# Hand-synchronised five-engine kernel for the max-aggregation layer plus masked attention layer: a three-stage software pipeline over 32 groups of four batches, with split-fp16 products

A Trainium2 kernel in raw Bass, reviewed for correctness before it was run.

## The reference

~~~python
import numpy as np
import jax
import jax.numpy as jnp
def _softmax(x, axis=-1):
    return jax.nn.softmax(x, axis=axis)
def _gelu(x):
    return jax.nn.gelu(x, approximate=True)
def _silu(x):
    return jax.nn.silu(x)
def _sigmoid(x):
    return jax.nn.sigmoid(x)
def _layernorm(x, axis=-1, eps=1e-05):
    m = jnp.mean(x, axis=axis, keepdims=True)
    v = jnp.var(x, axis=axis, keepdims=True)
    return (x - m) / jnp.sqrt(v + eps)
def _scatter_add(tgt, idx, src, axis=0):
    return tgt.at[idx].add(src)
def _segment_sum(src, seg, n):
    return jax.ops.segment_sum(src, seg, n)
kernel_name = 'mk_adj_preln_d2_adj_r2_bc7299'
def setup_inputs(seed: int=0):
    np.random.seed(seed)
    _w = jnp.asarray
    def _rec_inputs():
        import jax
        import jax.numpy as jnp
        _gk = jax.random.key(seed)
        x = -0.001547 + 1.001 * jax.random.normal(jax.random.fold_in(_gk, 1), (128, 128, 256), jnp.float32)
        _w = (1.0 + jnp.arange(128, dtype=jnp.float32)) ** (-0.5)
        _w = _w / _w.mean()
        _pij = jnp.clip(0.0625 * _w[:, None] * _w[None, :], 0.0, 1.0)
        _a = jax.random.uniform(jax.random.fold_in(_gk, 2), (128, 128)) < _pij
        _a = jnp.logical_or(_a, jnp.swapaxes(_a, -1, -2))
        _a = jnp.logical_or(_a, jnp.eye(128, dtype=bool))
        _af = _a.astype(jnp.float32)
        _af = _af * jax.random.uniform(jax.random.fold_in(_gk, 3), (128, 128), jnp.float32, 0.05, 0.237401)
        adj = _af
        return (x, adj)
    x, adj = _rec_inputs()
    def _L0_gnn_setup():
        import jax, jax.numpy as jnp
        import numpy as np
        key = jax.random.key(seed)
        k1, k2, k3, k4 = jax.random.split(key, 4)
        B, D, N = (4, 128, 256)
        scale = 1.0 / np.sqrt(2 * D)
        x = jax.random.normal(k1, (B, D, N), dtype=jnp.float32)
        W1 = jax.random.normal(k2, (D, D), dtype=jnp.float32) * scale
        W2 = jax.random.normal(k3, (D, D), dtype=jnp.float32) * scale
        b = jax.random.normal(k4, (D,), dtype=jnp.float32) * scale
        return {'x': x, 'W1': W1, 'W2': W2, 'b': b}
    _L0_gnn_all = _L0_gnn_setup()
    _L0_gnn_in = {k: v for k, v in _L0_gnn_all.items() if k in ('b',)}
    del _L0_gnn_all
    def _L1_gnn_setup():
        import jax, jax.numpy as jnp
        import numpy as np
        B, N, D, H = (16, 1025, 256, 8)
        LN_EPS = 1e-05
        def _make_mask(key, n):
            n_proto = n - 1
            adj = jax.random.bernoulli(key, 0.03, (n_proto, n_proto)).astype(jnp.float32)
            adj = jnp.clip(adj + adj.T + jnp.eye(n_proto, dtype=jnp.float32), 0.0, 1.0)
            mask = jnp.zeros((n, n), dtype=jnp.float32)
            mask = mask.at[0, :].set(1.0).at[:, 0].set(1.0)
            mask = mask.at[1:, 1:].set(adj)
            return mask
        key = jax.random.key(seed)
        ks = jax.random.split(key, 7)
        s = 1.0 / np.sqrt(D)
        return {'x': jax.random.normal(ks[0], (B, N, D), dtype=jnp.float32), 'w_qkv': jax.random.uniform(ks[1], (D, 3 * D), dtype=jnp.float32, minval=-s, maxval=s), 'w_proj': jax.random.uniform(ks[2], (D, D), dtype=jnp.float32, minval=-s, maxval=s), 'b_proj': jnp.zeros((D,), dtype=jnp.float32), 'ln_gamma': jnp.ones((D,), dtype=jnp.float32), 'ln_beta': jnp.zeros((D,), dtype=jnp.float32), 'attn_mask': _make_mask(ks[3], N)}
    _L1_gnn_all = _L1_gnn_setup()
    _L1_gnn_in = {k: v for k, v in _L1_gnn_all.items() if k in ('w_qkv', 'w_proj', 'b_proj', 'ln_gamma', 'ln_beta')}
    del _L1_gnn_all
    return {'x': x, 'adj': adj, 'L0_gnn_b': _L0_gnn_in['b'], 'L1_gnn_w_qkv': _L1_gnn_in['w_qkv'], 'L1_gnn_w_proj': _L1_gnn_in['w_proj'], 'L1_gnn_b_proj': _L1_gnn_in['b_proj'], 'L1_gnn_ln_gamma': _L1_gnn_in['ln_gamma'], 'L1_gnn_ln_beta': _L1_gnn_in['ln_beta']}
def reference(x, adj, L0_gnn_b, L1_gnn_w_qkv, L1_gnn_w_proj, L1_gnn_b_proj, L1_gnn_ln_gamma, L1_gnn_ln_beta):
    import jax
    import jax.numpy as jnp
    def _L0_gnn_ref(x, W1, W2, b):
        import jax, jax.numpy as jnp
        import numpy as np
        A = jnp.einsum('od,bdn->bon', W1, x)
        C = jnp.einsum('od,bdn->bon', W2, x) + b[None, :, None]
        pre = A[:, :, None, :] + (C - A)[:, :, :, None]
        out = jnp.max(jax.nn.relu(pre), axis=-1)
        return out
    def _L1_gnn_ref(x, w_qkv, w_proj, b_proj, ln_gamma, ln_beta, attn_mask):
        import jax, jax.numpy as jnp
        import numpy as np
        B, N, D, H = (16, 1025, 256, 8)
        LN_EPS = 1e-05
        def _make_mask(key, n):
            n_proto = n - 1
            adj = jax.random.bernoulli(key, 0.03, (n_proto, n_proto)).astype(jnp.float32)
            adj = jnp.clip(adj + adj.T + jnp.eye(n_proto, dtype=jnp.float32), 0.0, 1.0)
            mask = jnp.zeros((n, n), dtype=jnp.float32)
            mask = mask.at[0, :].set(1.0).at[:, 0].set(1.0)
            mask = mask.at[1:, 1:].set(adj)
            return mask
        b, n, d = x.shape
        hd = d // H
        scale = hd ** (-0.5)
        qkv = (x @ w_qkv).reshape(b, n, 3, H, hd).transpose(2, 0, 3, 1, 4)
        q, k, v = (qkv[0], qkv[1], qkv[2])
        attn = jnp.einsum('bhnd,bhmd->bhnm', q, k) * scale
        attn = jnp.where(attn_mask[None, None] == 0, -jnp.inf, attn)
        attn = jax.nn.softmax(attn, axis=-1)
        o = jnp.einsum('bhnm,bhmd->bhnd', attn, v).transpose(0, 2, 1, 3).reshape(b, n, d)
        o = o @ w_proj + b_proj
        mu = jnp.mean(o, axis=-1, keepdims=True)
        var = jnp.mean(jnp.square(o - mu), axis=-1, keepdims=True)
        ln = (o - mu) * jax.lax.rsqrt(var + LN_EPS) * ln_gamma + ln_beta
        return o + ln
    h = jnp.maximum(_layernorm(x, axis=-1), 0.0)
    x = x + _L0_gnn_ref(h, adj, adj, L0_gnn_b)
    h = jnp.maximum(_layernorm(x, axis=-1), 0.0)
    x = x + _L1_gnn_ref(h, L1_gnn_w_qkv, L1_gnn_w_proj, L1_gnn_b_proj, L1_gnn_ln_gamma, L1_gnn_ln_beta, adj)
    return x
_drawn_inputs = setup_inputs
def setup_inputs(seed=0):
    import zlib
    import numpy as np
    out = dict(_drawn_inputs(seed))
    spreads = {'L1_gnn_b_proj': (0.0, 0.1), 'L1_gnn_ln_gamma': (1.0, 0.2), 'L1_gnn_ln_beta': (0.0, 0.1)}
    factors = {}
    for name, (base, spread) in spreads.items():
        noise = np.random.default_rng([zlib.crc32(name.encode()), seed]).standard_normal(out[name].shape)
        drawn = base * np.exp(spread * noise) if base else spread * noise
        out[name] = jnp.asarray(drawn.astype(out[name].dtype))
    for name, factor in factors.items():
        out[name] = (out[name] * factor).astype(out[name].dtype)
    return out
~~~

## The kernel

A first version; none has passed the check yet.

The kernel fuses both layers. The first layer reduces to one number per node and batch, so the layer norm of `x` serves both layers. Each step works on four batches: projections for step t, attention scores, softmax and values for t-1, output projection and second norm for t-2. Products that feed the scores use fp16 high and low parts, and the row maximum enters the transposed scores as two extra contraction rows. Every engine runs its own `Fori` with monotone semaphores, and all eight PSUM banks are in use.

~~~python
from contextlib import ExitStack
import numpy as np
import concourse.bass as bass
from concourse import mybir
B, N, D = 128, 128, 256
H, HD = 8, 32
G = 4
STEPS = B // G
P = 128
DC = D // P
HC = P // HD
UNITS = G * DC
STACK = 3 * HD
ROWS = STACK + 2
WS = 16.0
MS = 32.0
MASKED = -1e30
SCALE = float(HD) ** -0.5 / (WS * WS)
EPS = 1e-5
SC_SLOTS = 3
P_SLOTS = 4
PAIRS = 4 * DC * G * N
DMAS = 3 * H
def build(nc, x, adj, bias0, w_qkv, w_proj, b_proj, gamma, beta, out):
    F32, F16, BF16 = mybir.dt.float32, mybir.dt.float16, mybir.dt.bfloat16
    ALU, ACT, AX = mybir.AluOpType, mybir.ActivationFunctionType, mybir.AxisListType
    with ExitStack() as ctx:
        def sb(name, shape, dt=F32):
            return ctx.enter_context(nc.sbuf_tensor(name, shape, dt))
        def ps(name, shape, dt=F32):
            return ctx.enter_context(nc.psum_tensor(name, shape, dt))
        def sem(name):
            return ctx.enter_context(nc.semaphore(name))
        adj_sb = sb("adj_sb", [P, N])
        w_sb = sb("w_sb", [P, DC, 3 * D])
        wp_sb = sb("wp_sb", [P, DC, D])
        gamma_sb = sb("gamma_sb", [P, D])
        beta_sb = sb("beta_sb", [P, D])
        bproj_sb = sb("bproj_sb", [P, D])
        bproj_r1 = sb("bproj_r1", [P, D])
        bproj_r2 = sb("bproj_r2", [P, D])
        bias0_sb = sb("bias0_sb", [P, 1])
        w_hi = sb("w_hi", [P, DC, 3 * D], F16)
        w_lo = sb("w_lo", [P, DC, 3 * D], F16)
        adjT_hi = sb("adjT_hi", [P, N], F16)
        adjT_lo = sb("adjT_lo", [P, N], F16)
        mask_q = sb("mask_q", [P, HC, N], BF16)
        mask_k = sb("mask_k", [P, HC, N], BF16)
        bp_parts = sb("bp_parts", [P, 3, D], F16)
        bp_rows = sb("bp_rows", [P, D], F16)
        ones16 = sb("ones16", [P, P], F16)
        identf = sb("identf", [P, P])
        ident16 = sb("ident16", [P, P], F16)
        identb = sb("identb", [P, P], BF16)
        sel_sum = sb("sel_sum", [P, UNITS, HD])
        sel_row = sb("sel_row", [P, UNITS, HC, HD])
        mhalf = sb("mhalf", [P, G])
        x_sb = sb("x_sb", [P, 2, G, D])
        y_sb = sb("y_sb", [P, 2, G, D])
        st1 = sb("st1", [P, G, 6])
        mv1 = sb("mv1", [P, G, 2])
        negm1 = sb("negm1", [P, G])
        ve1 = sb("ve1", [P, G])
        rstd1 = sb("rstd1", [P, G])
        z_sb = sb("z_sb", [P, G, D])
        h_hi = sb("h_hi", [P, G, D], F16)
        h_lo = sb("h_lo", [P, G, D], F16)
        hT = sb("hT", [P, 2, DC, G, N], F16)
        amax = sb("amax", [P, G])
        l0 = sb("l0", [P, 2, G])
        v_sb = sb("v_sb", [P, 2, G, D])
        pairs = sb("pairs", [P, 2, DC, 2, G * N], F16)
        stack = sb("stack", [P, 2, 2, H, G, N], F16)
        smax = sb("smax", [P, H, G])
        crow = sb("crow", [H * G, 2, N], F16)
        p_sb = sb("p_sb", [P, P_SLOTS, HC, N])
        pv_sb = sb("pv_sb", [P, G, DC, N])
        rsum = sb("rsum", [P, N])
        oT = sb("oT", [P, G, DC, N])
        o_sb = sb("o_sb", [P, G, D])
        st2 = sb("st2", [P, G, 6])
        mv2 = sb("mv2", [P, G, 2])
        ve2 = sb("ve2", [P, G])
        rstd2 = sb("rstd2", [P, G])
        negm2 = sb("negm2", [P, G])
        nb2 = sb("nb2", [P, G])
        t_sb = sb("t_sb", [P, G, D])
        sc_ps = [ps(f"sc_ps{i}", [P, HC, N]) for i in range(SC_SLOTS)]
        a_ps = [ps(f"a_ps{i}", [P, G * N]) for i in range(2)]
        sum_ps = ps("sum_ps", [P, 4, N])
        pv_ps = ps("pv_ps", [P, 2, DC, N])
        ro_ps = ps("ro_ps", [P, 2, D])
        c_load = sem("c_load")
        pool_const = sem("pool_const")
        act_const = sem("act_const")
        dve_const = sem("dve_const")
        adjT_ps = sem("adjT_ps")
        x_loaded = sem("x_loaded")
        stats1 = sem("stats1")
        mv1_ready = sem("mv1_ready")
        norm1 = sem("norm1")
        z_ready = sem("z_ready")
        hhi_ready = sem("hhi_ready")
        hlo_ready = sem("hlo_ready")
        hT_psum = sem("hT_psum")
        hT_ready = sem("hT_ready")
        a_psum = sem("a_psum")
        amax_ready = sem("amax_ready")
        l0_ready = sem("l0_ready")
        v_psum = sem("v_psum")
        v_ready = sem("v_ready")
        qk_psum = sem("qk_psum")
        qkhi_ready = sem("qkhi_ready")
        qklo_ready = sem("qklo_ready")
        stacked = sem("stacked")
        s_psum = sem("s_psum")
        smax_ready = sem("smax_ready")
        maxT_psum = sem("maxT_psum")
        chi_ready = sem("chi_ready")
        clo_ready = sem("clo_ready")
        crow_in = sem("crow_in")
        st_psum = sem("st_psum")
        p_ready = sem("p_ready")
        pv_psum = sem("pv_psum")
        pv_ready = sem("pv_ready")
        rsum_ready = sem("rsum_ready")
        r_psum = sem("r_psum")
        oT_ready = sem("oT_ready")
        o_psum = sem("o_psum")
        o_ready = sem("o_ready")
        stats2 = sem("stats2")
        mv2_ready = sem("mv2_ready")
        norm2 = sem("norm2")
        t_ready = sem("t_ready")
        y_init = sem("y_init")
        y_beta = sem("y_beta")
        y_o = sem("y_o")
        tg_ready = sem("tg_ready")
        y_ready = sem("y_ready")
        stored = sem("stored")
        pool_zero = sem("pool_zero")
        xg = x.rearrange("(g b) n d -> g n b d", b=G)
        og = out.rearrange("(g b) n d -> g n b d", b=G)
        def wait(eng, s, value):
            if not isinstance(value, int) or value > 0:
                eng.wait_ge(s, value)
        def pipeline(eng, step):
            step(0, 0, True, False, False, True)
            step(1, 1, True, True, False, True)
            with eng.Fori(2, STEPS - 2, 2) as t:
                step(t, 0, True, True, True, True)
                step(t + 1, 1, True, True, True, True)
            step(STEPS - 2, 0, True, True, True, True)
            step(STEPS - 1, 1, True, True, True, False)
            step(STEPS, 0, False, True, True, False)
            step(STEPS + 1, 1, False, False, True, False)
        block = ctx.enter_context(nc.Block())
        @block.sync
        def _(sp):
            nc.sync.dma_start(x_sb[:, 0], xg[0]).then_inc(x_loaded, 16)
            nc.sync.dma_start(adj_sb[:], adj).then_inc(c_load, 16)
            nc.sync.dma_start(w_sb[:], w_qkv.rearrange("(c p) n -> p c n", p=P)).then_inc(c_load, 16)
            nc.sync.dma_start(wp_sb[:], w_proj.rearrange("(c p) n -> p c n", p=P)).then_inc(c_load, 16)
            nc.sync.dma_start(bias0_sb[:], bias0.rearrange("(p o) -> p o", o=1)).then_inc(c_load, 16)
            for vec, dst in ((gamma, gamma_sb), (beta, beta_sb), (b_proj, bproj_sb)):
                nc.sync.dma_start(dst[:], vec.rearrange("(o d) -> o d", o=1).to_broadcast([P, D])).then_inc(c_load, 16)
            def step(t, par, a, bc, d, prep):
                if prep:
                    wait(sp, y_init, 4 * t)
                    nc.sync.dma_start(x_sb[:, 1 - par], xg[t + 1]).then_inc(x_loaded, 16)
                if bc:
                    for part, done in enumerate((chi_ready, clo_ready)):
                        sp.wait_ge(done, t)
                        row = stack[STACK + part:STACK + part + 1, 1 - par, 0].rearrange("p h b n -> p (h b) n")
                        nc.sync.dma_start(row, crow[:, part]).then_inc(crow_in, 16)
                if a:
                    for j in range(DC):
                        wait(sp, qkhi_ready, 4 * t + 2 * j + 2)
                        wait(sp, qklo_ready, 4 * t + 2 * j + 2)
                        if j == 0:
                            wait(sp, st_psum, UNITS * (t - 1))
                        for i in range(HC):
                            head = slice(HD * i, HD * (i + 1))
                            high = bass.AP(pairs[:].tensor, HD * i * PAIRS + 2 * j * G * N,
                                           [[PAIRS, HD], [(2 * DC + 1) * G * N, 2], [1, G * N]])
                            for blk, src in enumerate((high, pairs[head, 0, j], pairs[head, 1, j])):
                                dst = stack[blk * HD:(blk + 1) * HD, par, :, HC * j + i]
                                nc.sync.dma_start(dst.rearrange("p s b n -> p s (b n)"), src).then_inc(stacked, 16)
                if d:
                    sp.wait_ge(y_ready, 4 * (t - 1))
                    nc.sync.dma_start(og[t - 2], y_sb[:, par]).then_inc(stored, 16)
            pipeline(sp, step)
            sp.wait_ge(stored, 16 * STEPS)
        @block.tensor
        def _(pe):
            pe.wait_ge(c_load, 16 * 7)
            pe.wait_ge(pool_const, 1)
            nc.tensor.transpose(sc_ps[0][:, 0, :], adj_sb[:], identf[:]).then_inc(adjT_ps, 1)
            pe.wait_ge(pool_const, 5)
            pe.wait_ge(dve_const, DVE_CONST)
            pe.wait_ge(act_const, ACT_CONST)
            def transpose_h(t, b):
                pe.wait_ge(hhi_ready, 4 * t + b + 1)
                pe.wait_ge(hlo_ready, 4 * t + b + 1)
                if b < 2:
                    wait(pe, v_ready, 2 * t - 1 + b)
                else:
                    pe.wait_ge(hT_ready, 4 * t + b - 1)
                to = a_ps[b % 2][:].bitcast(F16)
                for i, (h, c) in enumerate(((h_hi, 0), (h_hi, 1), (h_lo, 0), (h_lo, 1))):
                    mm = nc.tensor.transpose(to[:, i * N:(i + 1) * N], h[:, b, c * P:(c + 1) * P], ident16[:])
                mm.then_inc(hT_psum, 1)
            def layer0(t, i):
                pe.wait_ge(hT_ready, 4 * t + 3 + i)
                for k, (w, h) in enumerate(((adjT_hi, h_hi), (adjT_hi, h_lo), (adjT_lo, h_hi))):
                    mm = nc.tensor.matmul(a_ps[i][:], w[:], h[:, 2 * i:2 * i + 2].rearrange("p b d -> p (b d)"),
                                          start=(k == 0), stop=(k == 2))
                mm.then_inc(a_psum, 1)
            def project_qk(t, c):
                if c == 0:
                    pe.wait_ge(hT_ready, 4 * t + 4)
                if c < 2:
                    pe.wait_ge(amax_ready, 2 * t + c + 1)
                else:
                    pe.wait_ge(qkhi_ready, 4 * t + c - 1)
                    pe.wait_ge(qklo_ready, 4 * t + c - 1)
                col = (c % 2) * D + (c // 2) * P
                k = 0
                for w, part in ((w_hi, 0), (w_hi, 1), (w_lo, 0)):
                    for dc in range(DC):
                        mm = nc.tensor.matmul(a_ps[c % 2][:], w[:, dc, col:col + P],
                                              hT[:, part, dc].rearrange("p b n -> p (b n)"),
                                              start=(k == 0), stop=(k == 5))
                        k += 1
                mm.then_inc(qk_psum, 1)
            def project_v(t, i):
                pe.wait_ge(qkhi_ready, 4 * t + 3 + i)
                pe.wait_ge(qklo_ready, 4 * t + 3 + i)
                for bb in range(2):
                    k = 0
                    for part, w in ((0, w_hi), (1, w_hi), (0, w_lo)):
                        for dc in range(DC):
                            mm = nc.tensor.matmul(a_ps[i][:, bb * D:(bb + 1) * D], hT[:, part, dc, 2 * i + bb],
                                                  w[:, dc, 2 * D:3 * D], start=(k == 0), stop=(k == 5))
                            k += 1
                mm.then_inc(v_psum, 1)
            def scores(g, par, u):
                b, j = u // DC, u % DC
                if u == 0:
                    pe.wait_ge(stacked, 16 * DMAS * (g + 1))
                if u < SC_SLOTS:
                    wait(pe, p_ready, UNITS * (g - 1) + (8, 6, 7)[u])
                else:
                    pe.wait_ge(smax_ready, UNITS * g + u - SC_SLOTS + 1)
                to = sc_ps[u % SC_SLOTS]
                nc.tensor.matmul(to[:].rearrange("p h n -> p (h n)"), identb[:],
                                 mask_q[:].rearrange("p h n -> p (h n)"), start=True, stop=False, skip_group_check=True)
                for i in range(HC):
                    h = HC * j + i
                    mm = nc.tensor.matmul(to[:, i], stack[0:STACK, par, 0, h, b], stack[0:STACK, par, 1, h, b],
                                          start=False, stop=True, skip_group_check=True)
                mm.then_inc(s_psum, 1)
            def transpose_max(g):
                pe.wait_ge(smax_ready, UNITS * (g + 1))
                wait(pe, rsum_ready, g)
                nc.tensor.transpose(sum_ps[0:H * G, 1, :], smax[:].rearrange("p h b -> p (h b)"),
                                    identf[:]).then_inc(maxT_psum, 1)
            def scores_T(g, par, u):
                b, j = u // DC, u % DC
                if u == 0:
                    pe.wait_ge(crow_in, 32 * (g + 1))
                if u < SC_SLOTS:
                    pe.wait_ge(smax_ready, UNITS * g + 6 + u)
                else:
                    pe.wait_ge(p_ready, UNITS * g + u - SC_SLOTS + 1)
                to = sc_ps[(UNITS + u) % SC_SLOTS]
                nc.tensor.matmul(to[:].rearrange("p h n -> p (h n)"), identb[:],
                                 mask_k[:].rearrange("p h n -> p (h n)"), start=True, stop=False, skip_group_check=True)
                for i in range(HC):
                    h = HC * j + i
                    mm = nc.tensor.matmul(to[:, i], stack[0:ROWS, par, 1, h, b], stack[0:ROWS, par, 0, h, b],
                                          start=False, stop=True, skip_group_check=True)
                mm.then_inc(st_psum, 1)
            def values(g, par, u):
                b, j = u // DC, u % DC
                pe.wait_ge(p_ready, UNITS * g + u + 1)
                if j == 0:
                    if b % 2 == 0:
                        pe.wait_ge(v_ready, 2 * g + b // 2 + 1)
                    wait(pe, pv_ready, G * g + b - 1)
                if u == 0:
                    wait(pe, rsum_ready, g)
                for i in range(HC):
                    h = HC * j + i
                    nc.tensor.matmul(pv_ps[HD * i:HD * (i + 1), b % 2, j], v_sb[:, par, b, HD * h:HD * (h + 1)],
                                     p_sb[:, u % P_SLOTS, i], start=True, stop=True)
                for i in range(HC):
                    mm = nc.tensor.matmul(sum_ps[HD * i:HD * (i + 1), 0], sel_sum[:, u], p_sb[:, u % P_SLOTS, i],
                                          start=(u == 0), stop=(u == UNITS - 1), skip_group_check=True)
                mm.then_inc(pv_psum, 1)
            def spread(g, b):
                if b == 0:
                    pe.wait_ge(rsum_ready, g + 1)
                wait(pe, oT_ready, G * g + b)
                for j in range(DC):
                    mm = nc.tensor.matmul(ro_ps[:, 0, j * N:(j + 1) * N],
                                          sel_row[:, b * DC + j].rearrange("p h d -> p (h d)"), rsum[:],
                                          start=True, stop=True)
                mm.then_inc(r_psum, 1)
            def project_o(g, b):
                pe.wait_ge(oT_ready, G * g + b + 1)
                wait(pe, o_ready, G * g + b)
                nc.tensor.matmul(ro_ps[:, 1], ones16[:], bp_rows[:], start=True, stop=False)
                for j in range(DC):
                    mm = nc.tensor.matmul(ro_ps[:, 1], oT[:, b, j], wp_sb[:, j], start=False, stop=(j == DC - 1))
                mm.then_inc(o_psum, 1)
            ORDER = ("S0 T0 S1 R0 S2 T1 S3 O0 S4 T2 R1 S5 T3 O1 S6 R2 S7 L0 O2 M0 Q0 R3 O3 L1 "
                     "E0 Q1 E1 P0 E2 P1 Q2 E3 P2 E4 P3 Q3 E5 P4 V0 E6 P5 E7 P6 V1 P7").split()
            def step(t, par, a, bc, d, prep):
                for what in ORDER:
                    kind, i = what[0], int(what[1])
                    if kind == "T" and a:
                        transpose_h(t, i)
                    elif kind == "L" and a:
                        layer0(t, i)
                    elif kind == "Q" and a:
                        project_qk(t, i)
                    elif kind == "V" and a:
                        project_v(t, i)
                    elif kind == "S" and bc:
                        scores(t - 1, 1 - par, i)
                    elif kind == "M" and bc:
                        transpose_max(t - 1)
                    elif kind == "E" and bc:
                        scores_T(t - 1, 1 - par, i)
                    elif kind == "P" and bc:
                        values(t - 1, 1 - par, i)
                    elif kind == "R" and d:
                        spread(t - 2, i)
                    elif kind == "O" and d:
                        project_o(t - 2, i)
            pipeline(pe, step)
        @block.scalar
        def _(act):
            act.wait_ge(c_load, 16 * 7)
            nc.scalar.activation(w_hi[:], w_sb[:], ACT.Copy, scale=WS).then_inc(act_const, 1)
            nc.scalar.activation(bp_parts[:, 0], bproj_sb[:], ACT.Copy).then_inc(act_const, 1)
            act.wait_ge(adjT_ps, 1)
            nc.scalar.activation(adjT_hi[:], sc_ps[0][:, 0, :], ACT.Copy, scale=WS).then_inc(act_const, 1)
            def h_high(t, b):
                act.wait_ge(z_ready, G * t + b + 1)
                if b == 0:
                    wait(act, a_psum, 2 * t)
                    wait(act, hT_psum, G * t)
                nc.scalar.activation(h_hi[:, b], z_sb[:, b], ACT.Relu).then_inc(hhi_ready, 1)
            def take_hT(t, b):
                act.wait_ge(hT_psum, G * t + b + 1)
                if b == 0:
                    wait(act, v_psum, 2 * t)
                nc.scalar.activation(hT[:, :, :, b, :],
                                     a_ps[b % 2][:].bitcast(F16)[:, 0:4 * N].rearrange("p (s c n) -> p s c n", s=2, c=DC),
                                     ACT.Copy).then_inc(hT_ready, 1)
            def layer0_numbers(t, par):
                act.wait_ge(amax_ready, 2 * (t + 1))
                nc.scalar.activation(l0[:, par], amax[:], ACT.Relu, bias=bias0_sb[:, 0:1],
                                     scale=1.0 / WS).then_inc(l0_ready, 1)
            def start_y(g, par, b):
                if b == 0:
                    act.wait_ge(l0_ready, g + 1)
                    wait(act, stored, 16 * (g - 1))
                nc.scalar.activation(y_sb[:, par, b], x_sb[:, par, b], ACT.Identity,
                                     bias=l0[:, par, b:b + 1]).then_inc(y_init, 1)
            def take_v(t, par, i):
                act.wait_ge(v_psum, 2 * t + i + 1)
                nc.scalar.activation(v_sb[:, par, 2 * i:2 * i + 2].rearrange("p b d -> p (b d)"), a_ps[i][:],
                                     ACT.Copy).then_inc(v_ready, 1)
            def qk_high(t, c):
                act.wait_ge(qk_psum, 4 * t + c + 1)
                if c == 0:
                    wait(act, stacked, 16 * DMAS * t)
                nc.scalar.activation(pairs[:, c % 2, c // 2, c % 2], a_ps[c % 2][:], ACT.Copy).then_inc(qkhi_ready, 1)
            def max_high(g):
                act.wait_ge(maxT_psum, g + 1)
                wait(act, crow_in, 32 * g)
                nc.scalar.activation(crow[:, 0], sum_ps[0:H * G, 1, :], ACT.Copy, scale=-1.0 / MS).then_inc(chi_ready, 1)
            def exps(g, u):
                act.wait_ge(st_psum, UNITS * g + u + 1)
                wait(act, pv_psum, UNITS * g + u - P_SLOTS + 1)
                nc.scalar.activation(p_sb[:, u % P_SLOTS], sc_ps[(UNITS + u) % SC_SLOTS][:], ACT.Exp,
                                     scale=SCALE).then_inc(p_ready, 1)
            def take_pv(g, b):
                act.wait_ge(pv_psum, UNITS * g + DC * (b + 1))
                if b == 0:
                    wait(act, oT_ready, G * g)
                nc.scalar.activation(pv_sb[:, b], pv_ps[:, b % 2], ACT.Copy).then_inc(pv_ready, 1)
            def take_o(g, b):
                act.wait_ge(o_psum, G * g + b + 1)
                if b == 0:
                    wait(act, y_o, g)
                nc.scalar.activation(o_sb[:, b], ro_ps[:, 1], ACT.Copy).then_inc(o_ready, 1)
            def normalise_o(g, b):
                if b == 0:
                    act.wait_ge(norm2, 4 * (g + 1))
                    wait(act, y_ready, G * g)
                nc.scalar.activation(t_sb[:, b], o_sb[:, b], ACT.Identity, bias=nb2[:, b:b + 1],
                                     scale=rstd2[:, b:b + 1]).then_inc(t_ready, 1)
            ORDER = ("Y0 Y1 T0 Y2 T1 Y3 O0 T2 T3 O1 O2 M0 Q0 O3 L0 "
                     "E0 Q1 E1 E2 Q2 E3 A0 E4 Q3 A1 E5 N0 H0 E6 V0 A2 N1 H1 E7 N2 H2 V1 H3 N3 A3").split()
            def step(t, par, a, bc, d, prep):
                for what in ORDER:
                    kind, i = what[0], int(what[1])
                    if kind == "Y" and bc:
                        start_y(t - 1, 1 - par, i)
                    elif kind == "T" and a:
                        take_hT(t, i)
                    elif kind == "L" and a:
                        layer0_numbers(t, par)
                    elif kind == "Q" and a:
                        qk_high(t, i)
                    elif kind == "V" and a:
                        take_v(t, par, i)
                    elif kind == "M" and bc:
                        max_high(t - 1)
                    elif kind == "E" and bc:
                        exps(t - 1, i)
                    elif kind == "A" and bc:
                        take_pv(t - 1, i)
                    elif kind == "O" and d:
                        take_o(t - 2, i)
                    elif kind == "N" and d:
                        normalise_o(t - 2, i)
                    elif kind == "H" and prep:
                        h_high(t + 1, i)
            for b in range(G):
                h_high(0, b)
            pipeline(act, step)
        @block.vector
        def _(dve):
            nc.vector.memset(mhalf[:], -0.5).then_inc(dve_const, 1)
            nc.vector.memset(ones16[:], 1.0).then_inc(dve_const, 1)
            nc.vector.memset(bp_rows[:], 0.0).then_inc(dve_const, 1)
            for par in range(2):
                nc.vector.memset(stack[STACK:ROWS, par, 1], MS).then_inc(dve_const, 1)
            dve.wait_ge(c_load, 16 * 7)
            for i in range(HC):
                nc.vector.tensor_scalar(mask_q[:, i], adj_sb[:], 0.0, MASKED, ALU.is_equal, ALU.mult).then_inc(dve_const, 1)
            dve.wait_ge(act_const, 3)
            dve.wait_ge(adjT_ps, 1)
            for i in range(HC):
                nc.vector.tensor_scalar(mask_k[:, i], sc_ps[0][:, 0, :], 0.0, MASKED, ALU.is_equal, ALU.mult).then_inc(dve_const, 1)
            nc.vector.scalar_tensor_tensor(adjT_lo[:], sc_ps[0][:, 0, :], WS, adjT_hi[:], ALU.mult, ALU.subtract).then_inc(dve_const, 1)
            nc.vector.scalar_tensor_tensor(w_lo[:], w_sb[:], WS, w_hi[:], ALU.mult, ALU.subtract).then_inc(dve_const, 1)
            nc.vector.tensor_tensor(bproj_r1[:], bproj_sb[:], bp_parts[:, 0], ALU.subtract).then_inc(dve_const, 1)
            dve.wait_ge(dve_const, 16)
            nc.vector.tensor_copy(bp_parts[:, 1], bproj_r1[:]).then_inc(dve_const, 1)
            dve.wait_ge(dve_const, 17)
            nc.vector.tensor_tensor(bproj_r2[:], bproj_r1[:], bp_parts[:, 1], ALU.subtract).then_inc(dve_const, 1)
            dve.wait_ge(dve_const, 18)
            nc.vector.tensor_copy(bp_parts[:, 2], bproj_r2[:]).then_inc(dve_const, 1)
            dve.wait_ge(dve_const, 19)
            for i in range(3):
                nc.vector.tensor_copy(bp_rows[HD * i:HD * i + 1], bp_parts[HD * i:HD * i + 1, i]).then_inc(dve_const, 1)
            def stats_x(t, par):
                dve.wait_ge(x_loaded, 16 * (t + 1))
                wait(dve, mv1_ready, G * t)
                for b in range(G):
                    nc.vector.bn_stats(st1[:, b], x_sb[:, par, b]).then_inc(stats1, 1)
                dve.wait_ge(stats1, G * (t + 1))
                wait(dve, norm1, 3 * t)
                for b in range(G):
                    nc.vector.bn_aggr(mv1[:, b], st1[:, b]).then_inc(mv1_ready, 1)
            def h_low(t, b):
                dve.wait_ge(hhi_ready, G * t + b + 1)
                if b == 0:
                    wait(dve, a_psum, 2 * t)
                nc.vector.scalar_tensor_tensor(h_lo[:, b], z_sb[:, b], 0.0, h_hi[:, b], ALU.max,
                                               ALU.subtract).then_inc(hlo_ready, 1)
            def layer0_max(t, i):
                dve.wait_ge(a_psum, 2 * t + i + 1)
                if i == 0:
                    wait(dve, l0_ready, t)
                nc.vector.tensor_reduce(amax[:, 2 * i:2 * i + 2], a_ps[i][:].rearrange("p (b d) -> p b d", b=2), AX.X,
                                        ALU.max).then_inc(amax_ready, 1)
            def qk_low(t, c):
                dve.wait_ge(qkhi_ready, 4 * t + c + 1)
                if c == 0:
                    wait(dve, stacked, 16 * DMAS * t)
                nc.vector.tensor_tensor(pairs[:, 1 - c % 2, c // 2, c % 2], a_ps[c % 2][:], pairs[:, c % 2, c // 2, c % 2],
                                        ALU.subtract).then_inc(qklo_ready, 1)
            def row_max(g, u):
                b, j = u // DC, u % DC
                dve.wait_ge(s_psum, UNITS * g + u + 1)
                if u == 0:
                    wait(dve, maxT_psum, g)
                nc.vector.tensor_reduce(smax[:, HC * j:HC * (j + 1), b], sc_ps[u % SC_SLOTS][:], AX.X,
                                        ALU.max).then_inc(smax_ready, 1)
            def max_low(g):
                dve.wait_ge(chi_ready, g + 1)
                wait(dve, crow_in, 32 * g)
                nc.vector.scalar_tensor_tensor(crow[:, 1], sum_ps[0:H * G, 1, :], -1.0 / MS, crow[:, 0], ALU.mult,
                                               ALU.subtract).then_inc(clo_ready, 1)
            def invert_sums(g):
                dve.wait_ge(pv_psum, UNITS * (g + 1))
                wait(dve, r_psum, G * g)
                nc.vector.reciprocal(rsum[:], sum_ps[:, 0, :]).then_inc(rsum_ready, 1)
            def scale_o(g, b):
                dve.wait_ge(r_psum, G * g + b + 1)
                dve.wait_ge(pv_ready, G * g + b + 1)
                wait(dve, o_psum, G * (g - 1) + b + 1)
                nc.vector.tensor_tensor(oT[:, b].rearrange("p j n -> p (j n)"), ro_ps[:, 0],
                                        pv_sb[:, b].rearrange("p j n -> p (j n)"), ALU.mult).then_inc(oT_ready, 1)
            def stats_o(g, b):
                dve.wait_ge(o_ready, G * g + b + 1)
                nc.vector.bn_stats(st2[:, b], o_sb[:, b]).then_inc(stats2, 1)
            def aggregate_o(g):
                dve.wait_ge(stats2, G * (g + 1))
                wait(dve, norm2, 4 * g)
                for b in range(G):
                    nc.vector.bn_aggr(mv2[:, b], st2[:, b]).then_inc(mv2_ready, 1)
            ORDER = ("I0 S0 S1 S2 O0 S3 S4 S5 O1 B0 S6 S7 O2 B1 L0 M0 X0 Q0 O3 B2 L1 B3 G0 Q1 "
                     "Q2 Q3 H0 H1 H2 H3").split()
            def step(t, par, a, bc, d, prep):
                for what in ORDER:
                    kind, i = what[0], int(what[1])
                    if kind == "I" and d:
                        invert_sums(t - 2)
                    elif kind == "O" and d:
                        scale_o(t - 2, i)
                    elif kind == "B" and d:
                        stats_o(t - 2, i)
                    elif kind == "G" and d:
                        aggregate_o(t - 2)
                    elif kind == "S" and bc:
                        row_max(t - 1, i)
                    elif kind == "M" and bc:
                        max_low(t - 1)
                    elif kind == "L" and a:
                        layer0_max(t, i)
                    elif kind == "Q" and a:
                        qk_low(t, i)
                    elif kind == "X" and prep:
                        stats_x(t + 1, 1 - par)
                    elif kind == "H" and prep:
                        h_low(t + 1, i)
            stats_x(0, 0)
            for b in range(G):
                h_low(0, b)
            pipeline(dve, step)
        @block.gpsimd
        def _(pool):
            for i, m in enumerate((identf, ident16, identb)):
                nc.gpsimd.memset(m[:], 0.0).then_inc(pool_zero, 1)
                pool.wait_ge(pool_zero, i + 1)
                nc.gpsimd.affine_select(out=m[:], in_=m[:], compare_op=ALU.not_equal, fill=1.0, base=0,
                                        pattern=[[-1, P]], channel_multiplier=1).then_inc(pool_const, 1)
            nc.gpsimd.memset(sel_sum[:], 0.0).then_inc(pool_zero, 1)
            nc.gpsimd.memset(sel_row[:], 0.0).then_inc(pool_zero, 1)
            pool.wait_ge(pool_zero, 5)
            v = sel_sum[:].rearrange("p u (r e) -> p u r e", e=UNITS)
            nc.gpsimd.affine_select(out=v, in_=v, compare_op=ALU.not_equal, fill=WS, base=0,
                                    pattern=[[1, UNITS], [0, HD // UNITS], [-1, UNITS]],
                                    channel_multiplier=0).then_inc(pool_const, 1)
            nc.gpsimd.affine_select(out=sel_row[:], in_=sel_row[:], compare_op=ALU.not_equal, fill=1.0, base=0,
                                    pattern=[[-1, UNITS], [-HD, HC], [0, HD]],
                                    channel_multiplier=1).then_inc(pool_const, 1)
            def normalise_x(t, par):
                pool.wait_ge(mv1_ready, G * (t + 1))
                if isinstance(t, int) and t == 0:
                    pool.wait_ge(dve_const, 1)
                wait(pool, z_ready, G * t)
                nc.gpsimd.tensor_scalar(negm1[:], mv1[:, :, 0], -1.0, 0.0, ALU.mult, ALU.add).then_inc(norm1, 1)
                nc.gpsimd.tensor_scalar(ve1[:], mv1[:, :, 1], 1.0, EPS, ALU.mult, ALU.add).then_inc(norm1, 1)
                pool.wait_ge(norm1, 3 * t + 2)
                nc.gpsimd.tensor_tensor(rstd1[:], ve1[:], mhalf[:], ALU.pow).then_inc(norm1, 1)
                pool.wait_ge(norm1, 3 * t + 3)
                wait(pool, hhi_ready, G * t)
                wait(pool, hlo_ready, G * t)
                for b in range(G):
                    nc.gpsimd.tensor_scalar(z_sb[:, b], x_sb[:, par, b], negm1[:, b:b + 1], rstd1[:, b:b + 1],
                                            ALU.add, ALU.mult).then_inc(z_ready, 1)
            def add_beta(g, par):
                pool.wait_ge(y_init, G * (g + 1))
                for b in range(G):
                    nc.gpsimd.tensor_tensor(y_sb[:, par, b], y_sb[:, par, b], beta_sb[:], ALU.add).then_inc(y_beta, 1)
            def add_o(g, par):
                pool.wait_ge(o_ready, G * (g + 1))
                pool.wait_ge(y_beta, G * (g + 1))
                nc.gpsimd.tensor_tensor(y_sb[:, par], y_sb[:, par], o_sb[:], ALU.add).then_inc(y_o, 1)
            def normalise_o(g):
                pool.wait_ge(mv2_ready, G * (g + 1))
                wait(pool, t_ready, G * g)
                nc.gpsimd.tensor_scalar(negm2[:], mv2[:, :, 0], -1.0, 0.0, ALU.mult, ALU.add).then_inc(norm2, 1)
                nc.gpsimd.tensor_scalar(ve2[:], mv2[:, :, 1], 1.0, EPS, ALU.mult, ALU.add).then_inc(norm2, 1)
                pool.wait_ge(norm2, 4 * g + 2)
                nc.gpsimd.tensor_tensor(rstd2[:], ve2[:], mhalf[:], ALU.pow).then_inc(norm2, 1)
                pool.wait_ge(norm2, 4 * g + 3)
                nc.gpsimd.tensor_tensor(nb2[:], negm2[:], rstd2[:], ALU.mult).then_inc(norm2, 1)
            def finish(g, par, b):
                pool.wait_ge(t_ready, G * g + b + 1)
                nc.gpsimd.tensor_tensor(t_sb[:, b], t_sb[:, b], gamma_sb[:], ALU.mult).then_inc(tg_ready, 1)
                pool.wait_ge(tg_ready, G * g + b + 1)
                pool.wait_ge(y_o, g + 1)
                nc.gpsimd.tensor_tensor(y_sb[:, par, b], y_sb[:, par, b], t_sb[:, b], ALU.add).then_inc(y_ready, 1)
            def step(t, par, a, bc, d, prep):
                if bc:
                    add_beta(t - 1, 1 - par)
                if prep:
                    normalise_x(t + 1, 1 - par)
                if d:
                    normalise_o(t - 2)
                    add_o(t - 2, par)
                    for b in range(G):
                        finish(t - 2, par, b)
            pool.wait_ge(c_load, 16 * 7)
            normalise_x(0, 0)
            pipeline(pool, step)
DVE_CONST = 22
ACT_CONST = 3
_INS = ["x", "adj", "L0_gnn_b", "L1_gnn_w_qkv", "L1_gnn_w_proj", "L1_gnn_b_proj", "L1_gnn_ln_gamma", "L1_gnn_ln_beta"]
def kernel(**inputs):
    import concourse.bacc as bacc
    from concourse.bass_utils import run_bass_kernel_spmd
    nc = bacc.Bacc("TRN2", target_bir_lowering=False, num_devices=1)
    arrays, args = {}, []
    for name in _INS:
        a = np.ascontiguousarray(inputs[name])
        arrays[f"in_{name}"] = a
        args.append(nc.dram_tensor(f"in_{name}", a.shape, mybir.dt.from_np(a.dtype), kind="ExternalInput").ap())
    out = nc.dram_tensor("out", (B, N, D), mybir.dt.float32, kind="ExternalOutput").ap()
    build(nc, *args, out)
    r = run_bass_kernel_spmd(nc, [arrays], core_ids=[0])
    return r.results[0]["out"]
~~~

## The check

The check is the build for the chip, then a run in the instruction-level simulator with its race detector on. The run must end, and the outputs must be finite and agree with the reference within bounds. The ways it can end:

A. it passes
B. a data race: two accesses to the same memory (SBUF, PSUM or DRAM) that nothing orders, a PSUM bank conflict among them
C. a semaphore race: a wait that different increments can meet, or an increment or clear that is not ordered with a wait and can change what the wait sees
D. deadlock or hang: instructions wait on each other for ever, whether the build finds the cycle, the simulator stops, or the run times out
E. NaN or inf turns up in an output or on the way
F. wrong values: finite, but they differ from the reference by more than the check allows
G. a read of memory that was never written or still holds another tile's data, or an access out of bounds
H. the build refuses the kernel: no space, an operand or instruction that the hardware rules do not allow, or a check of the builder such as low-precision accumulation
I. the chip stops the program with an error

## The review, before the run

**Semaphores fed by DMA (least trust).**
- `c_load` is waited at 16*7, which is all seven loads. `stacked` is waited at multiples of 384, and the next 24 copies are issued only after `qkhi_ready`/`qklo_ready` of the following step, past every such wait. `stored` is safe: the store of g-1 is issued after `finish(g-1)`. Pool reaches that only after `add_beta(g)`, hence after every `start_y(g)`.
- `crow_in` in `max_low` may see the new high-row copy in flight. ACT already met 32*g before `chi_ready`, so that wait is closed.
- `x_loaded` is different at the start. SP issues `nc.sync.dma_start(x_sb[:, 0], xg[0]).then_inc(x_loaded, 16)`. In `step(0, ...)`, `wait(sp, y_init, 4 * t)` has value 0 and is skipped. `xg[1]` therefore goes out at once with `.then_inc(x_loaded, 16)`.
- Both loads may have been issued when DVE runs `dve.wait_ge(x_loaded, 16 * (t + 1))` with t=0. By `x_loaded` alone, sixteen can come from `xg[0]`, from `xg[1]`, or from a mixture. The Trainium skill's page "DMA: Bandwidth & Descriptors" says that completion is not FIFO per issuing engine and asks for one semaphore per in-flight slot.
- From t=1 the pattern is ordered: the load of t+1 needs `y_init` 4t. That follows `l0_ready` t, and DVE runs X0 before L1, so the earlier wait has already passed.

**PSUM banks.** Exactly eight banks are allocated.
- `sc_ps` slot reuse checks: S0/S1/S2 wait for exps 7/5/6, and E0/E1/E2 wait for row maxima 5/6/7. `a_ps` hand-offs T, L, Q, V all match their counts. `sum_ps` row 1 is read before P0 can start, through `clo_ready` and `crow_in`.
- `pv_ps` is double-buffered inside one bank. `take_pv(g, 0)` waits for P1, then reads half 0. P3 writes half 1 after exp 3 and waits for no `pv_ready` of batch 0. ACT reads and PE writes then share a bank and its quadrants with nothing ordering them.
- `ro_ps` does the same: `spread(g, b+1)` waits only for `oT_ready`, while `take_o(g, b)` reads `ro_ps[:, 1]`. The skill's page "PSUM — Partial Sum Buffer" calls this a collision even at disjoint columns. It first arises in step 1, later than the `x_loaded` wait.

**Accumulation bits.** The whole-bank mask matmul starts each score bank, and the four head matmuls add to it. `sum_ps` starts per quadrant at u=0, and nothing else starts there until u=7. The groups in `project_v` and `ro_ps` are completed before the next start.

**Deadlock.** One steady step was traced across PE, ACT, DVE, Pool and SP, as were steps 0, 1, 32 and 33. No cycle was found. `DVE_CONST` = 5+4+4+3+6 = 22 and `ACT_CONST` = 3 match.

**SBUF reuse.** `x_sb`, `y_sb`, `z_sb`, `h_hi`, `h_lo`, `hT`, `pairs`, `stack`, `p_sb`, `pv_sb`, `oT`, `o_sb` and `t_sb` each have a wait or a transitive chain. The footprint is about 132 KiB per partition.

**Layouts.** In `high`, q-high sits at 1024j and k-high 2560 elements later, which matches `(2 * DC + 1) * G * N`. Blocks 1 and 2 give (q-high, k-low) and (q-low, k-high). `sel_sum` fills row 32i+8r+u, so no reciprocal sees zero, and `sel_row` picks row 32i+u.

**Numerics.** The factor 256 in the scores is removed by `SCALE`, and 16 in v cancels 16 in the sums. Masked entries near -1e30 give exp 0, and the diagonal keeps every row alive. The first layer reduces correctly to `relu(max + b)`.

**Build.** Small doubts remain: the `[1, 32, 128]` against `[32, 128]` copy of `crow`, and `ALU.pow` in a Pool `tensor_tensor`.

The open choice is between the `x_loaded` ambiguity and the bank sharing. The first occurs earlier in the run.

A 0.12, B 0.32, C 0.40, D 0.03, E 0.01, F 0.02, G 0.01, H 0.08, I 0.01

Forecast: C

## The result

The version failed with a data race.

~~~text
PsumBankConflict: PSUM bank conflict (core 0): Activation READ(pv_ps) and the earlier PE WRITE(pv_ps) both use PSUM bank 6, partitions 0-31, and nothing orders them: the earlier instruction is PE instruction #189 and engine Activation is only synchronized with PE instructions through #188. Two engines may not access one 2048-byte PSUM bank within the same 32-partition quadrant at the same time, reads included and whether or not their bytes overlap (here partitions 0-31 on PE and 0-127 on Activation): the bank is one single-ported RAM per partition and the hardware does not arbitrate. On trn2 the NEFF runs to completion and NRT reports TRAINIUM_NC_ERROR_TYPE_PSUM_COLLISION (NRT_EXEC_COMPLETED_WITH_ERR, code 1004), a colliding read can return corrupted data and a colliding Activation or DVE write is mostly dropped; measured for every pairing of a PE write, an Activation read or write and a DVE read or write in one block, clean across quadrants and across banks. Order the two with a semaphore wait, or put them on different banks. (neuron-cc's scheduler fences such pairs, in a pass concourse does not run; Tile serializes the accesses to each PSUM bank.)
Prior Instruction I-580 :  PE Matmult wait:S[p_ready]>=3 out=[dt.float32@pv_ps_set+256:[[512, 32], [1, 128]]] in=[dt.float32@p_sb_set+1024:[[2048, 128], [1, 128]], dt.float32@v_sb_set+256:[[2048, 128], [1, 32]]] start_tensor_calc=True stop_tensor_calc=True tile_size=(128, 32) tile_position=(0, 0) 
Current Instruction I-2388 : ACT Activation wait:S[pv_psum]>=2 out=[dt.float32@pv_sb_set:[[1024, 128], [1, 256]]] in=[dt.float32@pv_ps_set:[[512, 128], [1, 256]], 0, 1, 0] func=ActivationFunctionType.Copy  update:S[pv_ready]++1
~~~

## The repair

A later version passed the same check. Against the failing version:

~~~diff
--- before.py
+++ after.py
@@ -55,6 +55,8 @@
         sel_sum = sb("sel_sum", [P, UNITS, HD])
         sel_row = sb("sel_row", [P, UNITS, HC, HD])
         mhalf = sb("mhalf", [P, G])
+        dve_cell = sb("dve_cell", [P, 2])
+        pool_cell = sb("pool_cell", [P, 4])
         x_sb = sb("x_sb", [P, 2, G, D])
         y_sb = sb("y_sb", [P, 2, G, D])
         st1 = sb("st1", [P, G, 6])
@@ -88,7 +90,7 @@
         sc_ps = [ps(f"sc_ps{i}", [P, HC, N]) for i in range(SC_SLOTS)]
         a_ps = [ps(f"a_ps{i}", [P, G * N]) for i in range(2)]
         sum_ps = ps("sum_ps", [P, 4, N])
-        pv_ps = ps("pv_ps", [P, 2, DC, N])
+        pv_ps = ps("pv_ps", [P, 2 * DC, N])
         ro_ps = ps("ro_ps", [P, 2, D])
         c_load = sem("c_load")
         pool_const = sem("pool_const")
@@ -165,9 +167,6 @@
             for vec, dst in ((gamma, gamma_sb), (beta, beta_sb), (b_proj, bproj_sb)):
                 nc.sync.dma_start(dst[:], vec.rearrange("(o d) -> o d", o=1).to_broadcast([P, D])).then_inc(c_load, 16)
             def step(t, par, a, bc, d, prep):
-                if prep:
-                    wait(sp, y_init, 4 * t)
-                    nc.sync.dma_start(x_sb[:, 1 - par], xg[t + 1]).then_inc(x_loaded, 16)
                 if bc:
                     for part, done in enumerate((chi_ready, clo_ready)):
                         sp.wait_ge(done, t)
@@ -175,10 +174,11 @@
                         nc.sync.dma_start(row, crow[:, part]).then_inc(crow_in, 16)
                 if a:
                     for j in range(DC):
-                        wait(sp, qkhi_ready, 4 * t + 2 * j + 2)
-                        wait(sp, qklo_ready, 4 * t + 2 * j + 2)
                         if j == 0:
                             wait(sp, st_psum, UNITS * (t - 1))
+                        both = sp.snap(4 * t + 2 * j + 2) if not isinstance(t, int) else 4 * t + 2 * j + 2
+                        wait(sp, qkhi_ready, both)
+                        wait(sp, qklo_ready, both)
                         for i in range(HC):
                             head = slice(HD * i, HD * (i + 1))
                             high = bass.AP(pairs[:].tensor, HD * i * PAIRS + 2 * j * G * N,
@@ -186,11 +186,7 @@
                             for blk, src in enumerate((high, pairs[head, 0, j], pairs[head, 1, j])):
                                 dst = stack[blk * HD:(blk + 1) * HD, par, :, HC * j + i]
                                 nc.sync.dma_start(dst.rearrange("p s b n -> p s (b n)"), src).then_inc(stacked, 16)
-                if d:
-                    sp.wait_ge(y_ready, 4 * (t - 1))
-                    nc.sync.dma_start(og[t - 2], y_sb[:, par]).then_inc(stored, 16)
             pipeline(sp, step)
-            sp.wait_ge(stored, 16 * STEPS)
         @block.tensor
         def _(pe):
             pe.wait_ge(c_load, 16 * 7)
@@ -287,12 +283,13 @@
                 if j == 0:
                     if b % 2 == 0:
                         pe.wait_ge(v_ready, 2 * g + b // 2 + 1)
-                    wait(pe, pv_ready, G * g + b - 1)
+                    wait(pe, pv_ready, G * g + b)
                 if u == 0:
                     wait(pe, rsum_ready, g)
+                    pe.wait_ge(clo_ready, g + 1)
                 for i in range(HC):
                     h = HC * j + i
-                    nc.tensor.matmul(pv_ps[HD * i:HD * (i + 1), b % 2, j], v_sb[:, par, b, HD * h:HD * (h + 1)],
+                    nc.tensor.matmul(pv_ps[HD * i:HD * (i + 1), j], v_sb[:, par, b, HD * h:HD * (h + 1)],
                                      p_sb[:, u % P_SLOTS, i], start=True, stop=True)
                 for i in range(HC):
                     mm = nc.tensor.matmul(sum_ps[HD * i:HD * (i + 1), 0], sel_sum[:, u], p_sb[:, u % P_SLOTS, i],
@@ -301,7 +298,7 @@
             def spread(g, b):
                 if b == 0:
                     pe.wait_ge(rsum_ready, g + 1)
-                wait(pe, oT_ready, G * g + b)
+                wait(pe, o_ready, G * g + b)
                 for j in range(DC):
                     mm = nc.tensor.matmul(ro_ps[:, 0, j * N:(j + 1) * N],
                                           sel_row[:, b * DC + j].rearrange("p h d -> p (h d)"), rsum[:],
@@ -309,13 +306,12 @@
                 mm.then_inc(r_psum, 1)
             def project_o(g, b):
                 pe.wait_ge(oT_ready, G * g + b + 1)
-                wait(pe, o_ready, G * g + b)
                 nc.tensor.matmul(ro_ps[:, 1], ones16[:], bp_rows[:], start=True, stop=False)
                 for j in range(DC):
                     mm = nc.tensor.matmul(ro_ps[:, 1], oT[:, b, j], wp_sb[:, j], start=False, stop=(j == DC - 1))
                 mm.then_inc(o_psum, 1)
-            ORDER = ("S0 T0 S1 R0 S2 T1 S3 O0 S4 T2 R1 S5 T3 O1 S6 R2 S7 L0 O2 M0 Q0 R3 O3 L1 "
-                     "E0 Q1 E1 P0 E2 P1 Q2 E3 P2 E4 P3 Q3 E5 P4 V0 E6 P5 E7 P6 V1 P7").split()
+            ORDER = ("S0 T0 S1 R0 S2 T1 S3 O0 S4 T2 R1 S5 T3 O1 S6 R2 S7 L0 O2 M0 Q0 R3 L1 O3 "
+                     "E0 E1 Q1 P0 P1 E2 Q2 E3 P2 P3 E4 Q3 E5 P4 P5 V0 E6 E7 P6 P7 V1").split()
             def step(t, par, a, bc, d, prep):
                 for what in ORDER:
                     kind, i = what[0], int(what[1])
@@ -370,6 +366,9 @@
                     wait(act, stored, 16 * (g - 1))
                 nc.scalar.activation(y_sb[:, par, b], x_sb[:, par, b], ACT.Identity,
                                      bias=l0[:, par, b:b + 1]).then_inc(y_init, 1)
+            def load_x(t, par):
+                wait(act, y_init, G * (t - 1))
+                nc.scalar.dma_start(x_sb[:, par], xg[t]).then_inc(x_loaded, 16)
             def take_v(t, par, i):
                 act.wait_ge(v_psum, 2 * t + i + 1)
                 nc.scalar.activation(v_sb[:, par, 2 * i:2 * i + 2].rearrange("p b d -> p (b d)"), a_ps[i][:],
@@ -392,7 +391,7 @@
                 act.wait_ge(pv_psum, UNITS * g + DC * (b + 1))
                 if b == 0:
                     wait(act, oT_ready, G * g)
-                nc.scalar.activation(pv_sb[:, b], pv_ps[:, b % 2], ACT.Copy).then_inc(pv_ready, 1)
+                nc.scalar.activation(pv_sb[:, b], pv_ps[:, 0:DC], ACT.Copy).then_inc(pv_ready, 1)
             def take_o(g, b):
                 act.wait_ge(o_psum, G * g + b + 1)
                 if b == 0:
@@ -404,8 +403,8 @@
                     wait(act, y_ready, G * g)
                 nc.scalar.activation(t_sb[:, b], o_sb[:, b], ACT.Identity, bias=nb2[:, b:b + 1],
                                      scale=rstd2[:, b:b + 1]).then_inc(t_ready, 1)
-            ORDER = ("Y0 Y1 T0 Y2 T1 Y3 O0 T2 T3 O1 O2 M0 Q0 O3 L0 "
-                     "E0 Q1 E1 E2 Q2 E3 A0 E4 Q3 A1 E5 N0 H0 E6 V0 A2 N1 H1 E7 N2 H2 V1 H3 N3 A3").split()
+            ORDER = ("Y0 Y1 T0 Y2 T1 Y3 X0 O0 T2 T3 O1 O2 M0 Q0 O3 L0 "
+                     "E0 E1 Q1 A0 E2 Q2 E3 A1 E4 Q3 E5 A2 N0 H0 N1 H1 V0 E6 E7 H2 N2 A3 V1 H3 N3").split()
             def step(t, par, a, bc, d, prep):
                 for what in ORDER:
                     kind, i = what[0], int(what[1])
@@ -429,6 +428,8 @@
                         take_o(t - 2, i)
                     elif kind == "N" and d:
                         normalise_o(t - 2, i)
+                    elif kind == "X" and prep:
+                        load_x(t + 1, 1 - par)
                     elif kind == "H" and prep:
                         h_high(t + 1, i)
             for b in range(G):
@@ -467,6 +468,7 @@
                     nc.vector.bn_stats(st1[:, b], x_sb[:, par, b]).then_inc(stats1, 1)
                 dve.wait_ge(stats1, G * (t + 1))
                 wait(dve, norm1, 3 * t)
+                nc.vector.memset(dve_cell[:, 0:1], 0.0)
                 for b in range(G):
                     nc.vector.bn_aggr(mv1[:, b], st1[:, b]).then_inc(mv1_ready, 1)
             def h_low(t, b):
@@ -506,7 +508,8 @@
             def scale_o(g, b):
                 dve.wait_ge(r_psum, G * g + b + 1)
                 dve.wait_ge(pv_ready, G * g + b + 1)
-                wait(dve, o_psum, G * (g - 1) + b + 1)
+                if b == 0:
+                    wait(dve, o_psum, G * g)
                 nc.vector.tensor_tensor(oT[:, b].rearrange("p j n -> p (j n)"), ro_ps[:, 0],
                                         pv_sb[:, b].rearrange("p j n -> p (j n)"), ALU.mult).then_inc(oT_ready, 1)
             def stats_o(g, b):
@@ -515,6 +518,7 @@
             def aggregate_o(g):
                 dve.wait_ge(stats2, G * (g + 1))
                 wait(dve, norm2, 4 * g)
+                nc.vector.memset(dve_cell[:, 1:2], 0.0)
                 for b in range(G):
                     nc.vector.bn_aggr(mv2[:, b], st2[:, b]).then_inc(mv2_ready, 1)
             ORDER = ("I0 S0 S1 S2 O0 S3 S4 S5 O1 B0 S6 S7 O2 B1 L0 M0 X0 Q0 O3 B2 L1 B3 G0 Q1 "
@@ -563,11 +567,12 @@
             nc.gpsimd.affine_select(out=sel_row[:], in_=sel_row[:], compare_op=ALU.not_equal, fill=1.0, base=0,
                                     pattern=[[-1, UNITS], [-HD, HC], [0, HD]],
                                     channel_multiplier=1).then_inc(pool_const, 1)
+            def carry_waits(cell):
+                nc.gpsimd.tensor_tensor(pool_cell[:, cell:cell + 1], pool_cell[:, 0:1], pool_cell[:, 0:1], ALU.add)
             def normalise_x(t, par):
                 pool.wait_ge(mv1_ready, G * (t + 1))
-                if isinstance(t, int) and t == 0:
-                    pool.wait_ge(dve_const, 1)
                 wait(pool, z_ready, G * t)
+                carry_waits(1)
                 nc.gpsimd.tensor_scalar(negm1[:], mv1[:, :, 0], -1.0, 0.0, ALU.mult, ALU.add).then_inc(norm1, 1)
                 nc.gpsimd.tensor_scalar(ve1[:], mv1[:, :, 1], 1.0, EPS, ALU.mult, ALU.add).then_inc(norm1, 1)
                 pool.wait_ge(norm1, 3 * t + 2)
@@ -575,6 +580,7 @@
                 pool.wait_ge(norm1, 3 * t + 3)
                 wait(pool, hhi_ready, G * t)
                 wait(pool, hlo_ready, G * t)
+                carry_waits(2)
                 for b in range(G):
                     nc.gpsimd.tensor_scalar(z_sb[:, b], x_sb[:, par, b], negm1[:, b:b + 1], rstd1[:, b:b + 1],
                                             ALU.add, ALU.mult).then_inc(z_ready, 1)
@@ -589,6 +595,7 @@
             def normalise_o(g):
                 pool.wait_ge(mv2_ready, G * (g + 1))
                 wait(pool, t_ready, G * g)
+                carry_waits(3)
                 nc.gpsimd.tensor_scalar(negm2[:], mv2[:, :, 0], -1.0, 0.0, ALU.mult, ALU.add).then_inc(norm2, 1)
                 nc.gpsimd.tensor_scalar(ve2[:], mv2[:, :, 1], 1.0, EPS, ALU.mult, ALU.add).then_inc(norm2, 1)
                 pool.wait_ge(norm2, 4 * g + 2)
@@ -611,9 +618,15 @@
                     add_o(t - 2, par)
                     for b in range(G):
                         finish(t - 2, par, b)
+                    pool.wait_ge(y_ready, 4 * (t - 1))
+                    nc.gpsimd.dma_start(og[t - 2], y_sb[:, par]).then_inc(stored, 16)
+            nc.gpsimd.memset(pool_cell[:], 0.0).then_inc(pool_zero, 1)
+            pool.wait_ge(pool_zero, 6)
             pool.wait_ge(c_load, 16 * 7)
+            pool.wait_ge(dve_const, 1)
             normalise_x(0, 0)
             pipeline(pool, step)
+            pool.wait_ge(stored, 16 * STEPS)
 DVE_CONST = 22
 ACT_CONST = 3
 _INS = ["x", "adj", "L0_gnn_b", "L1_gnn_w_qkv", "L1_gnn_w_proj", "L1_gnn_b_proj", "L1_gnn_ln_gamma", "L1_gnn_ln_beta"]
~~~

## Which parts matter

Each of these was run through the same check:

- only the part of the repair at lines 58 to 170 (from `x_sb = sb("x_sb", [P, 2, G, D])`) of the failing version: was refused by the build ("AssertionError: matmul output free dimension mismatch: expected 128 (rhs free dimension), but got 1 /   line 341, in _: pipeline(pe, step) /   line 151, in pipeline: step(1, 1, True, True, False, True)")
- only the part of the repair at lines 178 to 295 (from `wait(sp, qkhi_ready, 4 * t + 2 * j + 2)`) of the failing version: was refused by the build ("AssertionError: matmul output free dimension mismatch: expected 128 (rhs free dimension), but got 256 /   line 340, in _: pipeline(pe, step) /   line 149, in pipeline: step(1, 1, True, True, False, True)")
- only the part of the repair at lines 304 to 373 (from `wait(pe, oT_ready, G * g + b)`) of the failing version: failed with a data race, as before
- the repair without its part at lines 178 to 295 (from `wait(sp, qkhi_ready, 4 * t + 2 * j + 2)`) of the failing version: was refused by the build ("AssertionError: matmul output free dimension mismatch: expected 128 (rhs free dimension), but got 1 /   line 340, in _: pipeline(pe, step) /   line 151, in pipeline: step(1, 1, True, True, False, True)")
- the repair without its part at lines 395 to 432 (from `nc.scalar.activation(pv_sb[:, b], pv_ps[:, b % 2], ACT.Copy).then_inc(`) of the failing version: was refused by the build ("AssertionError: activation free size mismatch: AP[0] has 256 elements per partition, AP[1] has 128 elements per partition /   line 435, in _: pipeline(act, step) /   line 151, in pipeline: step(1, 1, True, True, False, True)")
- the repair without its part at lines 566 to 617 (from `def normalise_x(t, par):`) of the failing version: deadlocked ("DeadlockException: Deadlock detected! / simulate(): machine quiescent with 28 timeline(s) still parked — deadlock: /   core 0 I-1118: parked on DeviceAcquire { device: Engine { engine: PE, component: WAIT_STAGE }, role: OTHER, parts: DeviceParts { mask: 65535, mode: 0 } }")

## Why

`ps("pv_ps", [P, 2, DC, N])` is 2 × 2 × 128 float32, or 2048 bytes per partition: one PSUM bank. The index `b % 2` therefore picks a half of one bank, not a second bank. The wait in `values`, `wait(pe, pv_ready, G * g + b - 1)`, lets PE start batch b when ACT has copied out batches only up to b-2. That protects bytes but not the bank.

The message can be counted out.
- **PE side.** The write waits `S[p_ready]>=3`, which is `UNITS * g + u + 1` for g=0, u=2, so b=1, j=0. Offset 256 in `pv_ps` is half 1. `p_sb` offset 1024 is slot 2, and partitions 0-31 are i=0. This is the first matmul of P2 in `step(1, ...)`. Its `pv_ready` value is 0+1-1 = 0, so `wait` emits nothing.
- **ACT side.** The read waits `S[pv_psum]>=2`, which is `take_pv(0, 0)`, A0.
- **Why #188 and #189.** ACT runs `E3 A0`, and its E3 waits `st_psum` 4, the last matmul of PE's E3. PE's order is `E3 P2`, so ACT knows PE through E3 and the next instruction is P2's first matmul. P2 needs only the third exp, which ACT issues before E3 and A0, so neither side holds the other.

The same gap recurs in every group. P2, P4 and P6 wait for 4g, 4g+1 and 4g+2, while ACT's A0, A1 and A2 bring `pv_ready` to 4g+1, 4g+2 and 4g+3.

By the code, `wait(pe, pv_ready, G * g + b)` is the cure: P2 now needs A0, P4 needs A1 and P6 needs A2. It gives real ordering. The new shape `[P, 2 * DC, N]` with writes to `pv_ps[..., j]` and reads of `pv_ps[:, 0:DC]` follows from it. Only one batch can use the bank at a time, so the second half serves nothing.

`ro_ps` is also one bank and has the same fault in the code. `spread(g, b+1)` writes row 0 after `oT_ready` only, while `take_o(g, b)` may be reading row 1. DVE's `scale_o(g, b+1)` may read row 0 during that copy too. `wait(pe, o_ready, G * g + b)` in `spread` orders both. This first arises in step 2, after the reported stop, and no run isolates it.

The part runs decide less than they seem to. Lines 304 to 373, with the `spread` wait and PE's `ORDER`, failed as before, so they do not cure the reported pair. Lines 58 to 170 alone, lines 178 to 295 alone, and the repair without either 178 to 295 or 395 to 432 were all refused on operand sizes. They split one change of the `pv_ps` layout. No run isolates the `pv_ready` line.

The repair without lines 566 to 617 deadlocked. By the code, that mix has dropped SP's store and lacks Pool's. ACT's `wait(act, stored, 16 * (g - 1))` then waits for an increment that no instruction makes. The message does not name `stored`.

Not part of this conflict are `carry_waits`, the `dve_cell` memsets, `sp.snap`, the moved store and the single `o_psum` wait. The extra `clo_ready` wait repeats an order that already ran through `crow_in`. Moving the x loads after `xg[0]` to ACT does close the two-loads-in-flight start on `x_loaded`, because ACT's first X0 follows `h_high(0, b)`, which needs the first load through `z_ready`. The evidence does not settle why the helper instructions were added.

By the code, a smaller repair of the two bank conflicts is the `pv_ready` value and the `spread` wait, layout unchanged. It was not run, and it leaves the `x_loaded` start as it was.

## On a chip

Yes, if the two overlap in time, which nothing prevents. The Trainium skill's page "PSUM — Partial Sum Buffer" reports a TensorE write against a ScalarE read in one bank and quadrant as `PSUM_COLLISION` with status 1004, raised at disjoint columns too, and says that colliding reads mostly get wrong data. The tool message says the same; no chip run of this kernel is shown.

## The review in hindsight

The review named the cause and chose another letter. It said of `pv_ps` that "ACT reads and PE writes then share a bank and its quadrants with nothing ordering them", cited the disjoint-column rule, and found the twin in `ro_ps`. It gave B 0.32 and C 0.40.

The step that went wrong was to choose by "The first occurs earlier in the run." That order is right, but the choice took for granted that the detector would stop at the shared `x_loaded` count. A0 depends on that wait through `z_ready` and the projections, so the run had passed it when the conflict was raised. How the detector treats two loads of one queue on one semaphore was not checked, and the code does not show it. The bank conflict needed no such assumption: 2048 bytes, one bank, one missing wait. The run does not clear the `x_loaded` start for a chip.

A smaller point is that the review named P3 as the writer of half 1. P3 does write it, and nothing orders it with A0, but P2 writes it first: u=2 gives b=1 and j=0. P2 needs only the third exp, and its `pv_ready` value is 0 for g=0. Putting u=2 into the wait would have shown both.

## What to carry to other kernels

When a PSUM tensor is double-buffered, compute its bytes: two column halves of one 2 KiB bank are not two buffers, because the bank, in each 32-partition quadrant, is what must be ordered. For each producer trip into such a bank, put numbers into its wait and check that the consumer's read of the previous trip has finished, not the one before it. Check readers on two engines in the same way. When two faults compete in a forecast, separate what follows from a stated hardware rule from what depends on how a detector treats a pattern.
